# A change to a kernel

A Trainium2 kernel in raw Bass. Each change is traced through the code before it is run; then its result is given, and at the end why.

## The inputs

From the reference program:

~~~python
kernel_name = 'mk_xattn_ffn_d4_seqx_r4_2f8135'
~~~

The reference program's inputs, by name, type and shape:

~~~text
x: float32 [8, 112, 512]
ctx_2048: float32 [8, 375, 512]
mask_BxSx4224_bf0: bool [8, 112, 1056]
L0_xattn_wq: float32 [512, 512]
L0_xattn_wk: float32 [512, 512]
L0_xattn_wv: float32 [512, 512]
L0_xattn_wo: float32 [512, 512]
L0_ffn_w_gate: float32 [2048, 512]
L0_ffn_w_up: float32 [2048, 512]
L0_ffn_w_down: float32 [512, 2048]
L1_xattn_wq: float32 [512, 2048]
L1_xattn_wk: float32 [512, 512]
L1_xattn_wv: float32 [512, 512]
L1_xattn_wo: float32 [2048, 512]
L1_xattn_wk_ctx: float32 [512, 512]
L1_xattn_wv_ctx: float32 [512, 512]
L1_xattn_q_norm_w: float32 [128]
L1_xattn_k_norm_w: float32 [128]
L1_ffn_w_gate: float32 [2048, 512]
L1_ffn_w_up: float32 [2048, 512]
L1_ffn_w_down: float32 [512, 2048]
L2_xattn_Wq: float32 [512, 512]
L2_xattn_Wg: float32 [512, 512]
L2_xattn_bg: float32 [512]
L2_xattn_Wkv: float32 [1024, 512]
L2_xattn_Wo: float32 [512, 512]
L2_ffn_weight: float32 [512, 512]
L2_ffn_bias: float32 [512]
L3_xattn_wq: float32 [512, 512]
L3_xattn_bq: float32 [512]
L3_xattn_wkv: float32 [1024, 512]
L3_xattn_bkv: float32 [1024]
L3_xattn_wp: float32 [512, 512]
L3_xattn_bp: float32 [512]
L3_ffn_gate_cp: float32 [8134]
L3_ffn_up_cp: float32 [8134]
L3_ffn_down_cp: float32 [8134]
~~~

## The kernel

This version passes the check below. Parts that the changes do not touch are left out, as marked.

~~~python
from contextlib import ExitStack
import concourse.bass as bass
from concourse import mybir
F32 = mybir.dt.float32
BF16 = mybir.dt.bfloat16
ALU = mybir.AluOpType
ACT = mybir.ActivationFunctionType
AX = mybir.AxisListType.X
RADD = bass.bass_isa.ReduceOp.add
P = 128
NB, T, D = 8, 112, 512
S, SP, NS = 375, 125, 3
KT = D // P
SK = S + T
F = 2048
FT, FC = F // P, F // 512
HD, NH, NG = 128, 16, 4
HW = 32
MAGIC = 12582912.0
LN_EPS = 1e-5
NCTRL = int(F * D / 128.9)
WF = KT * F
NT = NB * T // P
# ... lines 24 to 30 left out
        self.count, self.before, last = {}, {}, {}
# ... lines 32 to 36 left out
    def wait_filled(self, eng, b, n):
        eng.wait_ge(self.sem_filled, self.count[b, n])
    def wait_drained(self, eng, b, n):
        eng.wait_ge(self.sem_drained, self.count[b, n])
# ... lines 41 to 45 left out
        self.eng, self.sem, self.n = None, sem, 0
    def on(self, eng):
        self.eng = eng
        return self
# ... lines 50 to 53 left out
class Area:
    def __init__(self, region, at=0):
        self.region, self.at = region, at
    def get(self, n, /, rows=P, dt=F32, **dims):
        words = n if dt is F32 else (n + 1) // 2
        assert self.at + words <= self.region.shape[1], (self.at + words, self.region.shape)
        v = self.region[0:rows, self.at:self.at + words]
        self.at += words
        if dt is not F32:
            v = v.bitcast(dt)
        if dims:
            names = " ".join(dims)
            v = v.rearrange(f"p ({names}) -> p {names}", **dims)
        return v
def transposes(pe, pieces, idn):
    for dst, src in pieces:
# ... lines 70 to 76 left out
def build(nc, io, out, upto=8):
    with ExitStack() as ctx:
        def sb(name, shape, dt=F32):
            return ctx.enter_context(nc.sbuf_tensor(name, shape, dt))
        def dram(name, shape, dt=F32):
            return nc.dram_tensor(name, shape, dt, kind="Internal").ap()
        sems = {}
        def sem(name):
            if name not in sems:
                sems[name] = ctx.enter_context(nc.semaphore(name))
            return sems[name]
        psum = ctx.enter_context(nc.psum_tensor("psum", [P, 8 * 512], F32))
        bank = [psum[:, i * 512:(i + 1) * 512] for i in range(8)]
        X = sb("X", [P, NB * D])
        R0 = sb("R0", [P, 24576])
        R1 = sb("R1", [P, 12288])
        WK = sb("WK", [P, 11264])
        small = sb("small", [P, 3200 // 4])
        xr = X[0:T, :].rearrange("p (b d) -> p b d", b=NB)
# ... lines 96 to 108 left out
        stats = sm.get(6)
# ... lines 110 to 115 left out
        d_kv2 = dram("d_kv2", [P, NB, KT * 132])
# ... lines 117 to 124 left out
        def rings(stage, a_banks, a_order, d_banks, d_order, o_banks=None, o_order=None, tiles=NB):
# ... lines 126 to 139 left out
        dve_chain, pool_chain = Chain(sem("dve_step")), Chain(sem("pool_step"))
# ... lines 141 to 152 stand in the diff
        def prologue_stored(eng):
            for name, count in PROLOGUE_STORES:
                eng.wait_ge(sem(name), 16 * count)
        def ln_stats(dve, link, n, b, x=None):
            k, x = sum(TILES[:n]) + b, xr[:, b, :] if x is None else x
            rows = x.shape[0]
            link(dve.bn_stats(stats[0:rows, :], x))
            dve.bn_aggr(mv[0:rows, k % 2, :], stats[0:rows, :]).then_inc(sem("variance"), 1)
        def ln_power(pool, link, n, b, rows=T):
            k = sum(TILES[:n]) + b
            pool.wait_ge(sem("variance"), k + 1)
# ... lines 164 to 169 stand in the diff
            dve.wait_ge(sem("rstd"), k + 1)
            dve.wait_ge(sem("variance"), k + 1)
            return dve.tensor_scalar(dst, x, mv[0:rows, k % 2, 0:1], rv[0:rows, k % 2, 1:2],
                                     ALU.subtract, ALU.mult)
# ... lines 174 to 182 left out
        def iterations(lags, tiles=NB):
            for i in range(tiles + lags - 1):
                yield [i - lag if 0 <= i - lag < tiles else None for lag in range(lags)]
        def pieces(i):
            at = P * i
            while at < P * (i + 1):
                b = at // T
                z = min(P * (i + 1), T * (b + 1))
                yield b, slice(at - T * b, z - T * b), slice(at - P * i, z - P * i)
                at = z
        R = Area(R0, 3 * KT * F // 2)
# ... lines 194 to 205 left out
        R = Area(R0, 3 * KT * F // 2)
        split = R.get(8 * 64 * 21, dt=BF16, s=8, t=64, m=7, i=3)
        coefT = R.get(8 * 8 * P, dt=BF16, k=8, s=8, q=P)
        W = Area(R1)
# ... lines 210 to 214 left out
        W = Area(R1)
# ... lines 216 to 594 left out
        def attention0(stage, n):
            W = Area(R1)
# ... lines 597 to 631 left out
            def sync(sp, load_next):
                context_stored(sp)
                load_ctxV(sp, 0)
                load_ctxV(sp, 1)
                for j in range(5, NB):
                    sp.dma_start(xr[:, j, :], io.x[j]).then_inc(sem("x_loaded"), 16)
                for b in range(2, NB):
                    act_ring.wait_filled(sp, b - 2, "s")
                    load_ctxT(sp, b)
                    if b < 5:
                        load_next(sp, b - 2)
                    dve_ring.wait_filled(sp, b - 2, "o")
                    load_ctxV(sp, b)
                    store_coefficients(sp, b - 2)
                for b in (NB - 2, NB - 1):
                    store_coefficients(sp, b)
# ... lines 648 to 753 left out
            def dve(dve):
# ... lines 755 to 757 left out
                for b0, b1, b2 in iterations(3):
# ... lines 759 to 784 left out
                    if b1 is not None:
                        act_ring.wait_filled(dve, b1, "s")
# ... lines 787 to 793 stand in the diff
                    ln_power(pool, link, n, b)
            return dict(load=load_weights, load_ctxT=load_ctxT, sync=sync, pe=pe, act=act, dve=dve, pool=pool)
        def ternary_ffn(stage, n, m0, qb, silu, hadamard, last_values=None):
            W = Area(R0)
# ... lines 798 to 828 left out
            else:
# ... lines 830 to 836 stand in the diff
                    sp.dma_start(v, d_w[m0 + m]).then_inc(sem(f"{stage}_weights"), 16)
                if hadamard:
                    sp.dma_start(had, io.hadamard).then_inc(sem(f"{stage}_weights"), 16)
            def sync(sp):
                if hadamard:
                    last_values(sp)
                for i in range(NT):
                    if i >= 2:
                        sp.wait_ge(sem(f"{stage}_x{i % 2}"), arrived[i - 2])
                    for b, of, to in pieces(i):
                        updates[n - 1].wait_drained(sp, b, "y")
                        sp.dma_start(xf[i][to, :], xr[of, b, :]).then_inc(sem(f"{stage}_x{i % 2}"), 16)
            def back(sp):
# ... lines 850 to 859 stand in the diff
# ... lines 860 to 889 left out
                def down(b):
                    dve_ring.wait_free(pe, b, "y")
                    for c in range(FC):
                        act_ring.wait_drained(pe, b, f"hi{c}")
                        for ft in range(4 * c, 4 * c + 4):
                            ins = pe.matmul(dve_ring.bank["y"][:, :], hiT[:, ft, :], wd[:, ft, :],
# ... lines 896 to 903 stand in the diff
# ... lines 904 to 914 left out
# ... lines 915 to 921 stand in the diff
# ... lines 922 to 928 left out
# ... lines 929 to 935 stand in the diff
# ... lines 936 to 972 left out
                else:
                    for b0, b1, b2, b3 in iterations(4, NT):
# ... lines 975 to 982 left out
                        if b1 is not None:
# ... lines 984 to 1011 stand in the diff
# ... lines 1012 to 1036 left out
                if hadamard:
                    for b0, b1, b2, b3 in iterations(4, NT):
                        for c in range(FC):
                            if b1 is not None:
                                if b2 is not None:
                                    act_ring.wait_filled(dve, b2, f"h{c}")
# ... lines 1043 to 1052 stand in the diff
                            for half_w in (0, 1):
                                act_ring.wait_drained(dve, b2, f"w{2 * half_w + 1}")
                                butterfly(w0, w1, 1, slice(half_w * 1024, half_w * 1024 + 1024))
# ... lines 1056 to 1061 stand in the diff
                                dve.wait_ge(sem(f"{stage}_ysc"), b2)
                            link(dve.tensor_reduce(hm, w1, AX, ALU.max, apply_absolute_value=True))
                            scale_of_h(b2)
                else:
                    for b0, b1, b2, b3 in iterations(4, NT):
                        if b2 is not None:
# ... lines 1068 to 1077 left out
                                dve.wait_ge(sem(f"{stage}_ysc"), b2)
# ... lines 1079 to 1093 stand in the diff
                    pool.wait_ge(sem(f"{stage}_cx"), b + 1)
# ... lines 1095 to 1109 left out
                for b0, b1, b2 in iterations(3, NT):
                    if not hadamard and b2 is not None:
                        h_scales(b2)
                    if b0 is not None:
                        x_scales(b0)
                        if b0 + 1 < NT:
# ... lines 1116 to 1128 stand in the diff
            A = Area(WK)
# ... lines 1130 to 1137 left out
            prob = A.get(3 * SK, rows=T, s=3, k=SK)
# ... lines 1139 to 1145 stand in the diff
            rq = tok[0:T, 12:24].rearrange("p (s h) -> p s h", s=3)
# ... lines 1147 to 1196 left out
            def load_early(sp, turn_over):
                turn_over(sp)
                updates[0].wait_drained(sp, NB - 1, "y")
                for kt in range(KT):
                    sp.dma_start(wq[:, kt, :], io.wq1[:, kt, :]).then_inc(sem(f"{stage}_weights"), 16)
                for a in range(4):
                    sp.dma_start(wo[:, 4 * a:4 * a + 4, :], io.wo1[:, 4 * a:4 * a + 4, :]
# ... lines 1204 to 1215 stand in the diff
                    for g in range(NG):
                        cols, k = slice(g * HD, (g + 1) * HD), NG * b + g
                        if b:
                            act_ring.wait_filled(sp, b - 1, f"s{4 * g + 3}")
                            sp.wait_ge(sem(f"{stage}_ctxK"), 16 * k)
                        sp.dma_start(kT[:, g, :], d_k1[:, b, g * S:(g + 1) * S]).then_inc(sem(f"{stage}_ctxK"), 16)
                        if b:
                            dve_ring.wait_filled(sp, b - 1, f"o{g}")
                            sp.wait_ge(sem(f"{stage}_ctxV"), 16 * k)
                        sp.dma_start(ctxV[:, :, cols], d_v1[:, b].rearrange("p (n e) -> p n e", n=NS)[:, :, cols]
                                     ).then_inc(sem(f"{stage}_ctxV"), 16)
# ... lines 1227 to 1233 stand in the diff
                    act_ring.wait_free(pe, b, name)
# ... lines 1235 to 1251 left out
                for i in range(NB + 2):
                    for g, h in slots:
# ... lines 1254 to 1279 left out
                        if h == 2 and live((i, 0)):
# ... lines 1281 to 1286 stand in the diff
                                k = turn[i, "kn"]
# ... lines 1288 to 1298 left out
                        if live((b, j)):
# ... lines 1300 to 1305 left out
                            ins = product(pe, dve_ring.bank[f"o{m}"][0:T, (j % 4) * HD:(j % 4 + 1) * HD],
                                          [(probT[0:k, j % 2, t, :], ctxV[:, t, cols] if t < NS else vnew[:, b % 2, cols])
                                           for t, (k0, k) in enumerate(KEYS)])
# ... lines 1309 to 1315 stand in the diff
                             ).then_inc(act_ring.sem_drained, 1)
# ... lines 1317 to 1322 left out
                for i in range(NB + 2):
                    for g, h in slots:
# ... lines 1325 to 1338 left out
                        if h == 2 and live((i, 0)):
                            if g == 1:
                                drain(i, "xnT", xnT)
                            if g == 2:
                                squares(i, "kn")
                            if g == 3:
                                drain(i, "kT", kTn[:, i % 2])
                                act_ring.wait_filled(act, i, "vn")
                                act.copy(vnew[:, i % 2, :], act_ring.bank["vn"][0:T, :]).then_inc(act_ring.sem_drained, 1)
# ... lines 1348 to 1364 stand in the diff
                    return v[:, a:z].unsqueeze(1).to_broadcast([T, 4, z - a])
                def rotate_first(b, name, s):
                    act_ring.wait_drained(dve, b, name)
                    dve.tensor_reduce(ss, four(sq), AX, ALU.add).then_inc(sem(f"{stage}_squares"), 1)
# ... lines 1369 to 1385 left out
                for i in range(NB + 2):
                    for g, h in slots:
# ... lines 1388 to 1407 left out
                        if live((b, j)):
# ... lines 1409 to 1412 left out
# ... lines 1413 to 1425 stand in the diff
# ... lines 1426 to 1428 left out
                        if live((b, j)):
                            if h == 1:
                                rotate_first(b, f"q{j}", sq_)
# ... lines 1432 to 1438 stand in the diff
                    link(pool.tensor_scalar(ssp, ss, 1.0 / HD / factor ** 2, 1e-6 / factor ** 2, ALU.mult, ALU.add))
                    pool.tensor_tensor(dst, ssp, neghalf[0:T, 0:4], ALU.pow).then_inc(sem(f"{stage}_norms"), 1)
                for i in range(NB + 2):
                    for g in range(NG):
# ... lines 1443 to 1445 left out
                        if g == 0 and live((i, 0)):
# ... lines 1447 to 1461 stand in the diff
# ... lines 1462 to 1519 left out
            def dve(dve, u):
                k, t = units[u]
                if t is None:
                    return
                dve.wait_ge(sem("spline_first"), u + 1)
                if k < 16:
                    mask = side[:, k % 2, t:t + 1, :].to_broadcast([P, 2, P])
                else:
                    mask = side[:, k % 2, 2 * t:2 * t + 2, :]
                dve.copy_predicated(home(k, t), mask.bitcast(mybir.dt.uint16), pieces_of(u)[1]
                                    ).then_inc(sem("spline_second"), 1)
            return dict(load_early=load_early, load=load, pe=pe, act=act, dve=dve, units=len(units),
                        whole=pieces_upto[-1])
        def attention2(stage, n):
            W = Area(R1)
# ... lines 1535 to 1538 left out
# ... lines 1539 to 1550 stand in the diff
                range(4, 8), [("q", 1), ("g", 1), ("a0", 2), ("a1", 2), ("y", 3)])
            updates.append(dve_ring)
# ... lines 1553 to 1570 stand in the diff
# ... lines 1571 to 1607 left out
                    if b3 is not None:
                        act_ring.wait_drained(pe, b3, "oT")
                        dve_ring.wait_free(pe, b3, "y")
                        product(pe, dve_ring.bank["y"][0:T, :], [(oT[:, kt, :], wo[:, kt, :]) for kt in range(KT)]
# ... lines 1612 to 1618 stand in the diff
                             ).then_inc(act_ring.sem_drained, 1)
                for i, (b0, b1, b2, b3) in enumerate(iterations(4)):
# ... lines 1621 to 1641 left out
                    spline["act"](act, 8 * i + 7)
# ... lines 1643 to 1650 stand in the diff
                        q = dve_ring.bank["q"][0:T, :]
# ... lines 1652 to 1663 stand in the diff
                            act_ring.wait_filled(dve, b1 - 1, "fqT")
                        dve.scalar_tensor_tensor(fq, q, 0.0, ex, ALU.max, ALU.add).then_inc(dve_ring.sem_drained, 1)
# ... lines 1666 to 1671 stand in the diff
                    spline["dve"](dve, 8 * i + 3)
                    spline["dve"](dve, 8 * i + 4)
                    if b2 is not None:
# ... lines 1675 to 1689 left out
                        dve_ring.wait_drained(dve, b2, "a1")
# ... lines 1691 to 1693 left out
# ... lines 1694 to 1723 stand in the diff
                        for u in range(3):
                            spline["pe"](pe, 88 + 5 * i + u)
                    if b0 is not None:
                        pe.wait_ge(sem(f"{stage}_xn"), b0 + 1)
# ... lines 1728 to 1730 left out
# ... lines 1731 to 1742 stand in the diff
# ... lines 1743 to 1747 left out
                    for u in range(3, 5):
                        spline["act"](act, 88 + 5 * b + u)
# ... lines 1750 to 1779 stand in the diff
            sq, sp_ = W.get(D, rows=T), W.get(D, rows=T)
# ... lines 1781 to 1828 left out
            def sync(sp):
                x_ready(sp, n)
                sp.dma_start(bq, io.bq3.to_broadcast([T, D])).then_inc(sem(f"{stage}_bias"), 16)
                sp.dma_start(bp, io.bp3.to_broadcast([T, D])).then_inc(sem(f"{stage}_bias"), 16)
                for b in range(NB):
                    if b >= 2:
                        s_ring.wait_filled(sp, b - 2, f"s{NH - 1}")
                    sp.dma_start(kT[:, b % 2], d_k3[:, b].rearrange("p (c k) -> p c k", c=KT)
                                 ).then_inc(sem(f"{stage}_ctxK{b % 2}"), 16)
                    if b >= 2:
# ... lines 1839 to 1844 stand in the diff
# ... lines 1845 to 1945 left out
# ... lines 1946 to 1953 stand in the diff
                    link(dve.reciprocal(rr, c))
                    link(dve.tensor_scalar(v, v, rr, MAGIC, ALU.mult, ALU.add))
                for i in range(NB + 2):
                    for kind, j, lag in steps:
                        b = i - lag
# ... lines 1959 to 1964 stand in the diff
# ... lines 1965 to 1999 left out
                        elif kind == "y":
# ... lines 2001 to 2004 left out
                            dve.tensor_tensor(xr[:, b, :], xr[:, b, :], yb, ALU.add).then_inc(out_ring.sem_drained, 1)
            def pool(pool):
                x_ready(pool, n)
# ... lines 2008 to 2014 stand in the diff
# ... lines 2015 to 2032 left out
            def sync(sp):
                for i in range(NT):
                    if i >= 2:
                        sp.wait_ge(sem(f"{stage}_x{i % 2}"), arrived[i - 2])
                    if i >= 5:
                        updates[n - 1].wait_drained(sp, NB - 2, "y")
                    for b, of, to in pieces(i):
                        updates[n - 1].wait_drained(sp, b, "y")
                        sp.dma_start(xf[i][to, :], xr[of, b, :]).then_inc(sem(f"{stage}_x{i % 2}"), 16)
                for i in range(NT):
                    dve_ring.wait_drained(sp, i, "y")
                    sp.dma_start(rows[P * i:P * (i + 1), :], xf[i]).then_inc(sem("stored"), 16)
                sp.wait_ge(sem("stored"), 16 * NT)
# ... lines 2046 to 2097 left out
                def stats(i):
                    dve.wait_ge(sem(f"{stage}_x{i % 2}"), arrived[i])
                    ln_stats(dve, link, n, i, xf[i])
# ... lines 2101 to 2127 left out
        context, spline = context_part(), spline_weights()
        stages = [attention0("att0", 0), ternary_ffn("ffn0", 1, 0, 127.0, False, False), attention1("att1", 2),
                  ternary_ffn("ffn1", 3, 3, 128.0, True, True, lambda sp: stages[2]["last_values"](sp)), attention2("att2", 4), ternary_layer("layer", 5),
                  attention3("att3", 6), spline_ffn("ffn3", 7)]
        block = ctx.enter_context(nc.Block())
        @block.sync
        def _(sp):
# ... lines 2135 to 2140 stand in the diff
                stages[2]["sync"](sp, stages[3]["load"])
            if upto > 3:
# ... lines 2143 to 2157 stand in the diff
                    sp.dma_start(out[b], xr[:, b, :]).then_inc(sem("stored"), 16)
# ... lines 2159 to 2185 left out
    first = np.minimum(np.floor(t0), NCTRL - 2).astype(np.int64)
# ... lines 2187 to 2189 left out
    first, g, step = spline_grid()
# ... lines 2191 to 2215 left out
def kernel(**inputs):
# ... lines 2217 to 2227 left out
    first, _, _ = spline_grid()
# ... lines 2229 to 2247 left out
        causal=np.triu(np.full((T, T), -1e30, f32), 1),
        cos=np.cos(angle).astype(f32), sin=np.sin(angle).astype(f32), hadamard=had.astype(f32),
# ... lines 2250 to 2259 left out
    arrays, io = {}, SimpleNamespace()
    for name, v in a.items():
        v = np.ascontiguousarray(v)
        arrays[f"in_{name}"] = v
        io.__dict__[name] = nc.dram_tensor(f"in_{name}", v.shape, mybir.dt.from_np(v.dtype), kind="ExternalInput").ap()
# ... lines 2265 to 2268 left out
~~~

## The check

Each version is built for the chip and then run in the instruction-level simulator with its race detector on. The run must end, and the outputs must be finite and agree with the reference within bounds. A version can fail by a data race, a semaphore race, a deadlock, NaN or inf, wrong values, a read of memory that it has not written, or a refusal by the build. The simulator fills memory that was never written with NaN and refuses most reads of bytes that still belong to an earlier tile.

## Change 1, to the kernel above

~~~diff
--- before.py
+++ after.py
@@ -141,12 +141,13 @@
         updates = []
         TILES = [NB, NT, NB, NT, NB, NB, NB, NT]
         def x_ready(eng, n):
+            updates[n - 1].wait_drained(eng, TILES[n - 1] - 1, "y")
+        def x_back(eng, n, b=None):
             if n in (2, 4):
-                eng.wait_ge(sem(f"{'ffn0' if n == 2 else 'ffn1'}_back"), 16 * sum(len(list(pieces(i))) for i in range(NT)))
-            elif n:
-                updates[n - 1].wait_drained(eng, NB - 1, "y")
-            else:
-                raise ValueError(n)
+                for i in range(NT):
+                    count = [at for at, _, _ in pieces(i)]
+                    if b is None or b in count:
+                        eng.wait_ge(sem(f"back{i}"), 16 * len(count) * (n // 2))
         def context_stored(eng):
             for name, count in PROLOGUE_STORES[:5]:
                 eng.wait_ge(sem(name), 16 * count)
@@ -164,6 +165,10 @@
             link(pool.tensor_scalar(rv[0:rows, k % 2, 0:1], mv[0:rows, k % 2, 1:2], 1.0, LN_EPS, ALU.mult, ALU.add))
             pool.tensor_tensor(rv[0:rows, k % 2, 1:2], rv[0:rows, k % 2, 0:1], neghalf[0:rows, 0:1],
                                ALU.pow).then_inc(sem("rstd"), 1)
+        def ln_first(dve, n, xn, done):
+            x_back(dve, n, 0)
+            ln_stats(dve, dve_chain.on(dve), n, 0)
+            ln_apply(dve, n, 0, xn).then_inc(done, 1)
         def ln_apply(dve, n, b, dst, x=None):
             k, x = sum(TILES[:n]) + b, xr[:, b, :] if x is None else x
             rows = x.shape[0]
@@ -787,7 +792,11 @@
                         link(dve.tensor_reduce(nmax, act_ring.bank["s"][0:T, 0:SK], AX, ALU.max, negate=True))
                         dve.tensor_scalar(nmax, nmax, scale, None, ALU.mult).then_inc(sem(f"{stage}_max"), 1)
                     if b2 is not None:
+                        if b2 == NB - 1:
+                            stages[n + 1]["first"](dve)
                         add_to_x(dve, dve_ring, b2)
+                    if b2 == 2:
+                        stages[2]["prepare"](dve)
             def pool(pool):
                 link = pool_chain.on(pool)
                 for b in range(NB):
@@ -830,7 +839,7 @@
                 order = [(f"g{c}", G) for c in range(3)] + [(f"hi{c}", 3) for c in range(FC)] + [("g3", G)]
             act_ring, dve_ring = rings(stage, range(5), order + [("xiT", Q)],
                                        range(5, 8), [(f"u{c}", G) for c in range(FC)] + [("y", 3)], tiles=NT)
-            updates.append(None)
+            updates.append(dve_ring)
             def load(sp, mats=range(3)):
                 for m in mats:
                     v = (wg, wu, wd)[m].rearrange("p a b -> p (a b)")
@@ -850,10 +859,8 @@
                 for i in range(NT):
                     dve_ring.wait_drained(sp, i, "y")
                     for b, of, to in pieces(i):
-                        sp.dma_start(xr[of, b, :], xf[i][to, :]).then_inc(sem(f"{stage}_back"), 16)
+                        sp.dma_start(xr[of, b, :], xf[i][to, :]).then_inc(sem(f"back{i}"), 16)
             def pe(pe):
-                x_ready(pe, n)
-                pe.wait_ge(sem(f"{stage}_weights"), 16 * (4 if hadamard else 3))
                 def gate_up(b, c):
                     act_ring.wait_drained(pe, b, "xiT")
                     for w, ring, g in ((wg, act_ring, f"g{c}"), (wu, dve_ring, f"u{c}")):
@@ -896,8 +903,11 @@
                                             start=ft == 0, stop=ft == FT - 1)
                     ins.then_inc(dve_ring.sem_filled, 1)
                 if hadamard:
-                    pe.wait_ge(sem(f"{stage}_signs"), 1)
-                    for b0, b1, b2, b3 in iterations(4, NT):
+                    for i, (b0, b1, b2, b3) in enumerate(iterations(4, NT)):
+                        if i == 1:
+                            x_ready(pe, n)
+                            pe.wait_ge(sem(f"{stage}_weights"), 16 * 4)
+                            pe.wait_ge(sem(f"{stage}_signs"), 1)
                         for c in range(FC):
                             if b2 is not None:
                                 turn_h(b2, c)
@@ -915,7 +925,10 @@
                         if b3 is not None:
                             down(b3)
                 else:
-                    for b0, b1, b2, b3 in iterations(4, NT):
+                    for i, (b0, b1, b2, b3) in enumerate(iterations(4, NT)):
+                        if i == 2:
+                            x_ready(pe, n)
+                            pe.wait_ge(sem(f"{stage}_weights"), 16 * 3)
                         for c in range(3):
                             if b2 is not None:
                                 gate_up(b2, c)
@@ -929,7 +942,6 @@
                         if b3 is not None:
                             down(b3)
             def act(act):
-                x_ready(act, n)
                 def gate(b, c):
                     act_ring.wait_filled(act, b, f"g{c}")
                     act.wait_ge(sem(f"{stage}_scales"), b + 1)
@@ -984,28 +996,32 @@
                             drain(b1, "xiT", xiT, BF16)
                         if b2 is not None:
                             scale(b2, h)
+            def stats(dve, i):
+                dve.wait_ge(sem(f"{stage}_x{i % 2}"), arrived[i])
+                ln_stats(dve, dve_chain.on(dve), n, i, xf[i])
+            def quantize_x(dve, b):
+                link = dve_chain.on(dve)
+                s = b % 4
+                link(ln_apply(dve, n, b, xn, xf[b]))
+                link(dve.tensor_reduce(amax, xn, AX, ALU.max, apply_absolute_value=True))
+                link(dve.tensor_scalar(cx[:, s:s + 1], amax, 1e-5, 1.0 / qb, ALU.max, ALU.mult))
+                dve.reciprocal(rx, cx[:, s:s + 1]).then_inc(sem(f"{stage}_cx"), 1)
+                dve.wait_ge(sem(f"{stage}_cx"), b + 1)
+                link(dve.tensor_scalar(xn, xn, rx, MAGIC, ALU.mult, ALU.add))
+                if b:
+                    act_ring.wait_filled(dve, b - 1, "xiT")
+                dve.tensor_scalar(xi, xn, -MAGIC, 127.0, ALU.add, ALU.min).then_inc(sem(f"{stage}_xi"), 1)
+            def first(dve):
+                stats(dve, 0)
+                quantize_x(dve, 0)
+                stats(dve, 1)
             def dve(dve):
                 x_ready(dve, n)
                 link = dve_chain.on(dve)
-                def stats(i):
-                    dve.wait_ge(sem(f"{stage}_x{i % 2}"), arrived[i])
-                    ln_stats(dve, link, n, i, xf[i])
-                stats(0)
                 if hadamard:
                     dve.wait_ge(sem(f"{stage}_weights"), 16 * 4)
                     dve.tensor_copy(plus_minus[:, 0, :], had)
                     dve.tensor_scalar(plus_minus[:, 1, :], had, -1.0, None, ALU.mult).then_inc(sem(f"{stage}_signs"), 1)
-                def quantize_x(b):
-                    s = b % 4
-                    link(ln_apply(dve, n, b, xn, xf[b]))
-                    link(dve.tensor_reduce(amax, xn, AX, ALU.max, apply_absolute_value=True))
-                    link(dve.tensor_scalar(cx[:, s:s + 1], amax, 1e-5, 1.0 / qb, ALU.max, ALU.mult))
-                    dve.reciprocal(rx, cx[:, s:s + 1]).then_inc(sem(f"{stage}_cx"), 1)
-                    dve.wait_ge(sem(f"{stage}_cx"), b + 1)
-                    link(dve.tensor_scalar(xn, xn, rx, MAGIC, ALU.mult, ALU.add))
-                    if b:
-                        act_ring.wait_filled(dve, b - 1, "xiT")
-                    dve.tensor_scalar(xi, xn, -MAGIC, 127.0, ALU.add, ALU.min).then_inc(sem(f"{stage}_xi"), 1)
                 def gated(b, c):
                     k = FC * b + c
                     piece = h[:, c * 512:(c + 1) * 512]
@@ -1043,10 +1059,10 @@
                                 gated(b1, c)
                         if b3 is not None:
                             quantize_h(b3)
-                        if b0 is not None:
-                            quantize_x(b0)
+                        if b0:
+                            quantize_x(dve, b0)
                             if b0 + 1 < NT:
-                                stats(b0 + 1)
+                                stats(dve, b0 + 1)
                         if b2 is not None:
                             if b2:
                                 dve.wait_ge(sem(f"{stage}_hi"), b2)
@@ -1056,6 +1072,8 @@
                             butterfly(w1, w0, 2)
                             butterfly(w0, w1, 3)
                         if b3 is not None:
+                            if b3 == NT - 1:
+                                stages[n + 1]["first"](dve)
                             update(b3)
                         if b2 is not None:
                             if b2:
@@ -1079,15 +1097,16 @@
                             link(dve.tensor_tensor(hm, hmax[:, 0:1], hmax[:, 1:2], ALU.max))
                             scale_of_h(b2)
                         if b3 is not None:
+                            if b3 == NT - 1:
+                                stages[n + 1]["first"](dve)
                             update(b3)
-                        if b0 is not None:
-                            quantize_x(b0)
+                        if b0:
+                            quantize_x(dve, b0)
                             if b0 + 1 < NT:
-                                stats(b0 + 1)
+                                stats(dve, b0 + 1)
                         if b2 is not None:
                             quantize_h(b2)
             def pool(pool):
-                x_ready(pool, n)
                 link = pool_chain.on(pool)
                 def x_scales(b):
                     s = b % 4
@@ -1116,13 +1135,13 @@
                             ln_power(pool, link, n, b0 + 1, P)
                     if hadamard and b2 is not None:
                         h_scales(b2)
-            return dict(load=load, sync=sync, back=back, pe=pe, act=act, dve=dve, pool=pool)
+            return dict(load=load, sync=sync, back=back, first=first, pe=pe, act=act, dve=dve, pool=pool)
         def attention1(stage, n):
             R = Area(R1)
             wq = R.get(WF, kt=KT, f=F)
             kT = R.get(NG * S, g=NG, k=S)
             kTn = R.get(2 * NG * T, s=2, g=NG, t=T)
-            later = R.get(T, rows=T, dt=BF16)
+            later = Area(R1, 12160).get(T, rows=T, dt=BF16)
             W = Area(R0, 12288)
             wo = W.get(WF, ft=FT, e=D)
             wk, wv = W.get(KT * D, kt=KT, e=D), W.get(KT * D, kt=KT, e=D)
@@ -1139,7 +1158,7 @@
             probT = A.get(2 * 4 * T, s=2, i=4, t=T)
             o = A.get(D, rows=T)
             oT = A.get(2 * 4 * T, s=2, h=4, t=T)
-            cos, sin, tmp = sq[:, 0:64], sq[:, 64:P], r2[:, 0:P]
+            cos, sin, tmp, causal = o[:, 0:64], o[:, 64:P], o[:, P:2 * P], o[:, 2 * P:2 * P + T]
             cq, sq_, ck, sk = (A.get(P, rows=T) for _ in range(4))
             ss, ssp = tok[0:T, 0:4], tok[0:T, 4:8]
             rk = tok[0:T, 8:12]
@@ -1204,12 +1223,14 @@
                                  ).then_inc(sem(f"{stage}_weights"), 16)
                 sp.dma_start(wk, io.wk1).then_inc(sem(f"{stage}_weights"), 16)
                 sp.dma_start(wv, io.wv1).then_inc(sem(f"{stage}_weights"), 16)
-            def sync(sp, load_next):
-                x_ready(sp, n)
-                for dst, src in ((cos, io.cos), (sin, io.sin), (r1[:, 0, 0:T], io.causal)):
+            def load_tables(sp):
+                for dst, src in ((cos, io.cos), (sin, io.sin), (causal, io.causal)):
                     sp.dma_start(dst, src).then_inc(sem(f"{stage}_tables"), 16)
                 sp.dma_start(cq, io.qnw.to_broadcast([T, P])).then_inc(sem(f"{stage}_tables"), 16)
                 sp.dma_start(ck, io.knw_row.to_broadcast([T, P])).then_inc(sem(f"{stage}_tables"), 16)
+            def sync(sp, load_next):
+                x_ready(sp, n)
+                x_back(sp, n)
                 for b in range(NB):
                     if b == 2:
                         load_next(sp)
@@ -1227,7 +1248,6 @@
             def context_at(b, g):
                 return 16 * (NG * b + g + 1) if b else 16 * NG
             def pe(pe):
-                x_ready(pe, n)
                 pe.wait_ge(sem(f"{stage}_weights"), 160)
                 def project(b, name, w):
                     act_ring.wait_drained(pe, b, "xnT")
@@ -1281,6 +1301,8 @@
                             if g == 1:
                                 pe.wait_ge(sem(f"{stage}_xn"), i + 1)
                                 turned(i, "xnT", xn)
+                                if i == 0:
+                                    x_ready(pe, n)
                             if g == 2:
                                 project(i, "kn", wk)
                             if g == 3:
@@ -1309,7 +1331,6 @@
                             if j % 4 == 3:
                                 ins.then_inc(dve_ring.sem_filled, 1)
             def act(act):
-                x_ready(act, n)
                 def drain(b, name, dst):
                     act_ring.wait_filled(act, b, name)
                     act.copy(dst, act_ring.bank[name][:, 0:4 * T].rearrange("p (h t) -> p h t", h=4)
@@ -1348,17 +1369,21 @@
                         b, j = group(i, g, -1)
                         if h == 3 and live((b, j)):
                             drain(b, f"oT{j}", oT[:, j % 2])
-            def dve(dve):
-                x_ready(dve, n)
+            def prepare(dve):
                 link = dve_chain.on(dve)
                 dve.wait_ge(sem(f"{stage}_tables"), 80)
-                link(dve.tensor_copy(later, r1[:, 0, 0:T]))
+                link(dve.tensor_copy(later, causal))
                 for c, s in ((cq, sq_), (ck, sk)):
                     link(dve.tensor_copy(tmp, c))
                     dve.scalar_tensor_tensor(s[:, 0:64], tmp[:, 64:128], -1.0, sin, ALU.mult, ALU.mult)
                     dve.tensor_tensor(s[:, 64:128], tmp[:, 0:64], sin, ALU.mult)
                     dve.tensor_tensor(c[:, 0:64], tmp[:, 0:64], cos, ALU.mult)
                     link(dve.tensor_tensor(c[:, 64:128], tmp[:, 64:128], cos, ALU.mult))
+            def first(dve):
+                ln_first(dve, n, xn, sem(f"{stage}_xn"))
+            def dve(dve):
+                x_ready(dve, n)
+                link = dve_chain.on(dve)
                 def four(v, a=0, z=P):
                     return v.rearrange("p (h e) -> p h e", h=4)[:, :, a:z]
                 def spread(v, a=0, z=P):
@@ -1413,13 +1438,15 @@
                             dve.tensor_copy(probT[0:T, j % 2, NS, :], src[0:T, NS * T:4 * T]
                                             ).then_inc(dve_ring.sem_drained, 1)
                         if (g, h) == (1, 3) and live((i - 2, 0)):
+                            if i - 2 == NB - 1:
+                                stages[n + 1]["first"](dve)
                             add_to_x(dve, dve_ring, i - 2)
                         if live((i, 0)):
-                            if (g, h) == (0, 3):
+                            if (g, h) == (0, 3) and i:
+                                x_back(dve, n, i)
                                 ln_stats(dve, link, n, i)
-                            if (g, h) == (1, 0):
-                                if i:
-                                    act_ring.wait_filled(dve, i - 1, "xnT")
+                            if (g, h) == (1, 0) and i:
+                                act_ring.wait_filled(dve, i - 1, "xnT")
                                 ln_apply(dve, n, i, xn).then_inc(sem(f"{stage}_xn"), 1)
                             if (g, h) == (2, 3):
                                 rotate_first(i, "kn", sk)
@@ -1432,7 +1459,6 @@
                             if h == 2:
                                 rotate_second(b, f"q{j}", cq)
             def pool(pool):
-                x_ready(pool, n)
                 link = pool_chain.on(pool)
                 def norms(k, dst, factor):
                     pool.wait_ge(sem(f"{stage}_squares"), k + 1)
@@ -1447,15 +1473,14 @@
                             ln_power(pool, link, n, i)
                         if g == 2 and live((i, 0)):
                             norms(turn[i, "kn"], rk, 1.0)
-            return dict(load=load_early, sync=sync, last_values=lambda sp: act_ring.wait_filled(sp, NB - 1, "vn"), pe=pe, act=act, dve=dve, pool=pool)
+            return dict(load=load_early, load_tables=load_tables, prepare=prepare, first=first, sync=sync, last_values=lambda sp: act_ring.wait_filled(sp, NB - 1, "vn"), pe=pe, act=act, dve=dve, pool=pool)
         def spline_weights():
             W = Area(R0)
             wgu = W.get(2 * WF, w=2, kt=KT, f=F)
             wd = W.get(WF, ft=FT, e=D)
             cgu = Area(R0, 16384).get(16 * 5 * P, dt=BF16, rows=84, k=16, s=5, q=P)
-            A = Area(WK, 7168)
-            cd = A.get(16 * 3 * P, dt=BF16, rows=84, k=16, s=3, q=P)
-            side = A.get(2 * 4 * P, dt=BF16, i=2, t=4, q=P)
+            cd = Area(R1, 8192).get(16 * 3 * P, dt=BF16, rows=84, k=16, s=3, q=P)
+            side = Area(WK, 10528).get(2 * 4 * P, dt=BF16, i=2, t=4, q=P)
             units = []
             for k in range(32):
                 units.append((k, None))
@@ -1539,12 +1564,13 @@
             low, ex = A.get(D, rows=T), A.get(D, rows=T)
             fq = A.get(D, rows=T)
             fqT = A.get(KT * T, kt=KT, t=T)
-            kv = A.get(2 * KT * 132, s=2, kt=KT, e=132)
             gl = A.get(D, rows=T)
             gate = A.get(2 * D, rows=T, s=2, e=D)
-            bg = A.get(D, rows=T)
             o = A.get(D, rows=T)
             oT = A.get(KT * T, kt=KT, t=T)
+            A = Area(WK, 8960)
+            bg = A.get(D, rows=T)
+            kv = A.get(2 * KT * 132, s=2, kt=KT, e=132)
             z = tok[0:T, 0:16].rearrange("p (c h) -> p c h", c=KT)
             act_ring, dve_ring = rings(
                 stage, range(2), [("fqT", 2), ("oT", 3), ("xnT", 0)],
@@ -1553,18 +1579,23 @@
             def load(sp):
                 for w, src in ((wq, io.wq2), (wg, io.wg2), (wo, io.wo2)):
                     sp.dma_start(w, src).then_inc(sem(f"{stage}_weights"), 16)
+                sp.dma_start(bg, io.bg2.to_broadcast([T, D])).then_inc(sem(f"{stage}_bias"), 16)
+                for b in range(2):
+                    load_kv(sp, b)
+            def load_kv(sp, b):
+                sp.dma_start(kv[:, b % 2], d_kv2[:, b].rearrange("p (c e) -> p c e", c=KT)
+                             ).then_inc(sem(f"{stage}_kv{b % 2}"), 16)
             def sync(sp):
-                x_ready(sp, n)
-                sp.dma_start(bg, io.bg2.to_broadcast([T, D])).then_inc(sem(f"{stage}_bias"), 16)
-                for b in range(NB):
-                    if b >= 2:
-                        dve_ring.wait_filled(sp, b - 2, "a1")
-                    sp.dma_start(kv[:, b % 2], d_kv2[:, b].rearrange("p (c e) -> p c e", c=KT)
-                                 ).then_inc(sem(f"{stage}_kv{b % 2}"), 16)
+                for b in range(2, NB):
+                    dve_ring.wait_filled(sp, b - 2, "a1")
+                    load_kv(sp, b)
+            def first(dve):
+                ln_first(dve, n, xn, sem(f"{stage}_xn"))
             def pe(pe):
-                x_ready(pe, n)
                 pe.wait_ge(sem(f"{stage}_weights"), 48)
                 for i, (b0, b1, b2, b3) in enumerate(iterations(4)):
+                    if i == 1:
+                        x_ready(pe, n)
                     spline["pe"](pe, 8 * i)
                     if b1 is not None:
                         act_ring.wait_drained(pe, b1, "xnT")
@@ -1612,7 +1643,6 @@
                                 ).then_inc(dve_ring.sem_filled, 1)
                     spline["pe"](pe, 8 * i + 7)
             def act(act):
-                x_ready(act, n)
                 def drain(b, g, dst):
                     act_ring.wait_filled(act, b, g)
                     act.copy(dst, act_ring.bank[g][:, 0:KT * T].rearrange("p (m t) -> p m t", m=KT)
@@ -1643,8 +1673,6 @@
             def dve(dve):
                 x_ready(dve, n)
                 link = dve_chain.on(dve)
-                ln_stats(dve, link, n, 0)
-                dve.wait_ge(sem(f"{stage}_bias"), 16)
                 for i, (b0, b1, b2, b3) in enumerate(iterations(4)):
                     if b1 is not None:
                         dve_ring.wait_filled(dve, b1, "q")
@@ -1652,12 +1680,12 @@
                         dve.tensor_scalar(low, q, 0.0, None, ALU.min).then_inc(sem(f"{stage}_low"), 1)
                     spline["dve"](dve, 8 * i + 0)
                     spline["dve"](dve, 8 * i + 1)
-                    if b0 is not None:
-                        if b0:
-                            act_ring.wait_filled(dve, b0 - 1, "xnT")
+                    if b0:
+                        act_ring.wait_filled(dve, b0 - 1, "xnT")
                         ln_apply(dve, n, b0, xn).then_inc(sem(f"{stage}_xn"), 1)
-                        if b0 + 1 < NB:
-                            ln_stats(dve, link, n, b0 + 1)
+                    if b0 is not None and b0 + 1 < NB:
+                        x_back(dve, n, b0 + 1)
+                        ln_stats(dve, link, n, b0 + 1)
                     if b1 is not None:
                         dve.wait_ge(sem(f"{stage}_exp"), b1 + 1)
                         if b1:
@@ -1666,6 +1694,8 @@
                         dve_ring.wait_filled(dve, b1, "g")
                         if b1:
                             dve.wait_ge(sem(f"{stage}_gate"), b1)
+                        else:
+                            dve.wait_ge(sem(f"{stage}_bias"), 16)
                         dve.tensor_tensor(gl, dve_ring.bank["g"][0:T, :], bg, ALU.add
                                           ).then_inc(dve_ring.sem_drained, 1)
                     spline["dve"](dve, 8 * i + 2)
@@ -1694,30 +1724,31 @@
                     spline["dve"](dve, 8 * i + 5)
                     spline["dve"](dve, 8 * i + 6)
                     if b3 is not None:
+                        if b3 == NB - 1:
+                            stages[n + 1]["first"](dve)
                         add_to_x(dve, dve_ring, b3)
                     spline["dve"](dve, 8 * i + 7)
             def pool(pool):
-                x_ready(pool, n)
                 link = pool_chain.on(pool)
                 for b in range(NB):
                     ln_power(pool, link, n, b)
-            return dict(load=load, sync=sync, pe=pe, act=act, dve=dve, pool=pool)
+            return dict(load=load, first=first, sync=sync, pe=pe, act=act, dve=dve, pool=pool)
         def ternary_layer(stage, n):
             w = Area(R1, 6144).get(KT * D, kt=KT, e=D)
             A = Area(WK)
             xn = A.get(D, rows=T)
             xnT = A.get(2 * KT * T, s=2, kt=KT, t=T)
-            bias = A.get(D, rows=T)
-            t = A.get(D, rows=T)
+            bias = Area(WK, 8192).get(D, rows=T)
             act_ring, dve_ring = rings(stage, range(2), [("xnT", 0)], range(4, 8), [("y", 1)])
             updates.append(dve_ring)
             def load(sp):
                 sp.dma_start(w.rearrange("p a b -> p (a b)"), d_w2).then_inc(sem(f"{stage}_weights"), 16)
-            def sync(sp):
-                x_ready(sp, n)
+            def load_bias(sp):
+                x_ready(sp, n - 1)
                 sp.dma_start(bias, io.bias2.to_broadcast([T, D])).then_inc(sem(f"{stage}_bias"), 16)
+            def first(dve):
+                ln_first(dve, n, xn, sem(f"{stage}_xn"))
             def pe(pe):
-                x_ready(pe, n)
                 pe.wait_ge(sem(f"{stage}_weights"), 16)
                 for i, (b0, b1) in enumerate(iterations(2)):
                     if i < NB:
@@ -1731,12 +1762,13 @@
                         for u in range(3, 5):
                             spline["pe"](pe, 88 + 5 * i + u)
                     if b1 is not None:
+                        if b1 == 0:
+                            x_ready(pe, n)
                         act_ring.wait_drained(pe, b1, "xnT")
                         dve_ring.wait_free(pe, b1, "y")
                         product(pe, dve_ring.bank["y"][0:T, :], [(xnT[:, b1 % 2, kt, :], w[:, kt, :]) for kt in range(KT)]
                                 ).then_inc(dve_ring.sem_filled, 1)
             def act(act):
-                x_ready(act, n)
                 for b in range(NB):
                     for u in range(3):
                         spline["act"](act, 88 + 5 * b + u)
@@ -1750,30 +1782,30 @@
             def dve(dve):
                 x_ready(dve, n)
                 link = dve_chain.on(dve)
-                ln_stats(dve, link, n, 0)
-                dve.wait_ge(sem(f"{stage}_bias"), 16)
                 for i, (b0, b1) in enumerate(iterations(2)):
                     if i < NB:
                         for u in range(3):
                             spline["dve"](dve, 88 + 5 * i + u)
-                    if b0 is not None:
-                        if b0:
-                            act_ring.wait_filled(dve, b0 - 1, "xnT")
+                    if b0:
+                        act_ring.wait_filled(dve, b0 - 1, "xnT")
                         ln_apply(dve, n, b0, xn).then_inc(sem(f"{stage}_xn"), 1)
-                        if b0 + 1 < NB:
-                            ln_stats(dve, link, n, b0 + 1)
+                    if b0 is not None and b0 + 1 < NB:
+                        ln_stats(dve, link, n, b0 + 1)
                     if i < NB:
                         for u in range(3, 5):
                             spline["dve"](dve, 88 + 5 * i + u)
                     if b1 is not None:
+                        if b1 == 0:
+                            dve.wait_ge(sem(f"{stage}_bias"), 16)
+                        if b1 == NB - 1:
+                            stages[n + 1]["first"](dve)
                         link(dve.tensor_tensor(xr[:, b1, :], xr[:, b1, :], bias, ALU.add))
                         add_to_x(dve, dve_ring, b1, ws[0:T, 6:7])
             def pool(pool):
-                x_ready(pool, n)
                 link = pool_chain.on(pool)
                 for b in range(NB):
                     ln_power(pool, link, n, b)
-            return dict(load=load, sync=sync, pe=pe, act=act, dve=dve, pool=pool)
+            return dict(load=load, load_bias=load_bias, first=first, pe=pe, act=act, dve=dve, pool=pool)
         def attention3(stage, n):
             W = Area(R1, 8192)
             wq, wp = (W.get(KT * D, dt=BF16, kt=KT, e=D) for _ in range(2))
@@ -1839,6 +1871,8 @@
                         o_ring.wait_filled(sp, b - 2, "o")
                     sp.dma_start(V[b % 2], d_v3[:, b].rearrange("p (n e) -> p n e", n=NS)
                                  ).then_inc(sem(f"{stage}_ctxV{b % 2}"), 16)
+            def first(dve):
+                ln_stats(dve, dve_chain.on(dve), n, 0)
             def pe(pe):
                 x_ready(pe, n)
                 pe.wait_ge(sem(f"{stage}_weights"), 64)
@@ -1946,8 +1980,6 @@
             def dve(dve):
                 x_ready(dve, n)
                 link = dve_chain.on(dve)
-                ln_stats(dve, link, n, 0)
-                dve.wait_ge(sem(f"{stage}_bias"), 32)
                 def scale_of(v, c):
                     link(dve.tensor_reduce(am, v, AX, ALU.max, apply_absolute_value=True))
                     link(dve.tensor_scalar(c, am, 1.0 / 127.0, 1e-8, ALU.mult, ALU.max))
@@ -1959,6 +1991,8 @@
                         if not 0 <= b < NB:
                             continue
                         if kind == "q":
+                            if b == 0:
+                                dve.wait_ge(sem(f"{stage}_bias"), 32)
                             out_ring.wait_filled(dve, b, "q")
                             link(dve.scalar_tensor_tensor(yb, out_ring.bank["q"][0:T, :], cx[:, b % 2:b % 2 + 1], sq,
                                                           ALU.mult, ALU.mult))
@@ -2008,7 +2042,7 @@
                 link = pool_chain.on(pool)
                 for b in range(NB):
                     ln_power(pool, link, n, b)
-            return dict(load=load, sync=sync, pe=pe, act=act, dve=dve, pool=pool)
+            return dict(load=load, first=first, sync=sync, pe=pe, act=act, dve=dve, pool=pool)
         def spline_ffn(stage, n):
             W = Area(R0)
             wg, wu = (W.get(WF, kt=KT, f=F) for _ in range(2))
@@ -2135,6 +2169,7 @@
             context["sync"](sp)
             stages[0]["sync"](sp, lambda sp, m: stages[1]["load"](sp, [m]))
             prologue_stored(sp)
+            stages[2]["load_tables"](sp)
             stages[2]["load"](sp, stages[1]["sync"])
             stages[1]["back"](sp)
             if upto > 2:
@@ -2143,15 +2178,19 @@
                 stages[3]["sync"](sp)
                 x_ready(sp, 3)
                 spline["load_early"](sp)
-                for n in (4, 5, 6):
+                spline["load"](sp)
+                for n in (4, 5):
                     stages[n]["load"](sp)
             if upto > 3:
                 stages[3]["back"](sp)
             for n in range(4, min(upto, 7)):
                 if n == 4:
+                    stages[5]["load_bias"](sp)
+                if n == 6:
                     x_ready(sp, n)
-                    spline["load"](sp)
-                stages[n]["sync"](sp)
+                    stages[n]["load"](sp)
+                if n != 5:
+                    stages[n]["sync"](sp)
             if upto < 8:
                 for b in range(NB):
                     updates[upto - 1].wait_drained(sp, b, "y")
~~~

### Trace

1. Hunks in order.
   - `x_ready` now waits for the preceding stage's last "y" drain. New `x_back` waits on `back0`..`back6`, and new `ln_first` does block 0's LayerNorm.
   - attention0's DVE loop calls `stages[1]["first"]` before the last update and `stages[2]["prepare"]` at the end of the pass with `b2 == 2`.
   - ternary_ffn appends its ring to `updates`, renames the back semaphore, moves its PE waits inside the loop, and moves x0 and stats into `first`.
   - attention1 moves `later` to R1 word 12160, puts cos, sin, tmp and causal in `o`, and splits out `load_tables`, `prepare` and `first`.
   - The spline moves `cd` to R1 8192 and `side` to WK 10528.
   - attention2 moves `bg` and `kv` to WK 8960, with early loads.
   - ternary_layer moves `bias` to WK 8192 and adds `load_bias`.
   - attention3 adds `first` and moves its bias wait.
   - The SP program calls `load_tables` after `prologue_stored` and moves the later loads.

2. `x_ready` and TILES: NT = 8*112/128 = 7. For n = 2 the wait is on `updates[1]`, tile 6, and ffn0 now appends a real ring there. For n = 1 it is `updates[0]`, block 7. Each list entry exists when the program closures run, so the indices hold.

3. `back{i}`: piece lists are i=0: blocks 0,1; i=1: 1,2; i=6: rows 768..895, blocks 6,7. Each tile has two pieces, so ffn0 adds 32 to each semaphore. At n = 2 the target is 16*2*1 = 32; at n = 4 it is 64. Could an ffn1 increment meet the n = 2 wait? attention1's `sync` runs `x_back(sp, n)` over all seven before the SP reaches stage 3's `back`, so ffn0's 32 are complete by then. DVE's n = 2 wait is met by them alone. The counting is sound.

4. ffn0 `first`, called in attention0 at `b2 == 7`: it waits for `arrived[0]` and `arrived[1]` on x0 and x1. Those loads need updates of blocks 0, 1 and 2, drained long before. Tiles 0 and 1 have no `i >= 2` wait. So the call itself does not need the update of block 7 that follows it. It does need the SP to get that far in its program, which depends on the next step.

5. `prepare` in attention0. The loop is `for b0, b1, b2 in iterations(3)`, and the generator yields `[i, i-1, i-2]`:
   - i=0: (0, None, None)
   - i=2: (2, 1, 0)
   - i=4: (4, 3, 2)
   - i=6: (6, 5, 4)
   - i=9: (None, None, 7)

   So the call comes at the end of i=4. It begins with `dve.wait_ge(sem(f"{stage}_tables"), 80)`.

6. Who brings `att1_tables` to 80? `load_tables` has three DMAs in its loop plus `cq` and `ck`: 5*16 = 80. The count matches. These are the DMAs formerly in attention1's `sync`. In the SP block the order is `context["sync"](sp)`, `stages[0]["sync"](...)`, `prologue_stored(sp)`, then `stages[2]["load_tables"](sp)`. The added SP line is the only call of `load_tables`.

7. Can the SP leave `stages[0]["sync"]` while DVE stands at i=4? That routine runs `for b in range(2, NB)`:
   - b=2 waits `act_ring.wait_filled(sp, 0, "s")` and `dve_ring.wait_filled(sp, 0, "o")`.
   - b=5 waits for s and o of block 3.
   - b=6 waits for block 4.
   - b=7 waits `dve_ring.wait_filled(sp, 5, "o")`.

   The SP waits sit in its one program, so every later DMA stands behind them.

8. What does "o" of block 5 need? It is the attention product over block 5's softmax. The shift for that softmax is made on DVE: `if b1 is not None: act_ring.wait_filled(dve, b1, "s")`, then `link(dve.tensor_reduce(nmax, ...))` and the increment of `att0_max`. b1 = 5 occurs at i=6. At i=4, DVE has made the maxima of blocks 0 to 3 only. ScalarE's softmax lines are left out, but an exponent that uses `nmax` for block 5 cannot precede the DVE instruction that produces it. Even block 4's maximum is at i=5, so b=6's wait on "o" of block 4 is already blocked.

9. Could an earlier DVE instruction supply it, out of program order? The Trainium skill's PSUM page states that VectorE's queue is strict FIFO, and its overview gives each engine its own instruction stream. The i=5 instructions follow the wait for 80 in that stream, so they are not reached. No other engine makes `nmax` in the printed lines.

10. The circle in values: DVE holds at `att1_tables >= 80` with the semaphore at 0. SP holds at b=6 at the latest, for want of "o" of block 4. PE cannot fill that without block 4's probabilities. Those need DVE's i=5 maximum, which stands behind the DVE wait. The transfers' speed plays no part: no table DMA has been issued at all. The previous form had no such loop, because its tables wait was in attention1's DVE program, after all eight blocks had been reduced.

11. Remaining places, briefly.
    - `later` takes 112 bf16 = 56 words at 12160, ending at 12216, inside R1's 12288.
    - `side` is 1024 bf16 = 512 words at 10528, ending at 11040, inside WK's 11264.
    - `kv` is 1056 words after `bg`'s 512 from 8960, ending exactly at 10528, where `side` starts.
    - `bias` ends at 8704, below `bg`.
    - `cd` is 16*3*128 bf16 = 3072 words at R1 8192, ending at 11264. attention3's `wq` also begins at R1 8192. Its load now comes after `x_ready(sp, 6)`, while spline units end with stage 5; the full unit list is left out.
    - The early writes of `cq`, `ck` and `o` may meet attention0's or ffn0's WK tiles. The layouts are left out, and the table DMAs are never issued in any case.

12. Weighing: the operands checked fit and are of kinds already used, so no printed line gives the build a reason to refuse. A WK or R1 overlap is possible but rests on unseen lines. The cycle of steps 7 to 10 holds on every schedule and is met in the first attention stage. The forecast is a standstill: DVE waiting for the tables, SP waiting for an attention output that DVE must first help to make.

Verdict before the run: it deadlocks (chance of passing: 4 in 100).

### Result

The version deadlocked.

~~~text
DeadlockException: Deadlock detected!
simulate(): machine quiescent with 33 timeline(s) still parked — deadlock:
  core 0 I-11150: parked on SemWait { wait: SyncWait { sync_type: semaphore, id: 106, ant_name: Some("act_filled"), wait_mode: sem_ge_imm, wait_value: Some(28), wait_reg: None }, receive_overhead_ns: 8 }
  core 0 I-14404: parked on SemWait { wait: SyncWait { sync_type: semaphore, id: 151, ant_name: Some("att1_tables"), wait_mode: sem_ge_imm, wait_value: Some(80), wait_reg: None }, receive_overhead_ns: 7 }
[cut]
~~~

## Trying a fix

Steps 5 to 10 found this fault: the parked wait `att1_tables` >= 80 is the first line of `prepare`, called at `b2 == 2`. The `act_filled` >= 28 line is another parked waiter; the rest is cut. `prepare` has to follow the SP's progress to `load_tables`.

~~~diff
--- before.py
+++ after.py
@@ -796,5 +796,5 @@
                             stages[n + 1]["first"](dve)
                         add_to_x(dve, dve_ring, b2)
-                    if b2 == 2:
+                    if b2 == NB - 1:
                         stages[2]["prepare"](dve)
             def pool(pool):
~~~

At `b2 == NB - 1` all maxima are made, and ffn0's `first`, called earlier in that pass, already waits for x loads that the SP issues after `load_tables`. The tables wait therefore adds no new cycle. Risks remain in left-out lines: `o`, `cq` and their neighbours may overlap WK tiles of attention0 or ffn0, and the earlier `spline["load"]` may hold the SP. The chosen offsets suggest that room was planned, so a pass is likelier than not. Chance of passing: 74 in 100.

The patched version failed with a data race.

~~~text
RaceCondition: Single-core race (core 0)
WRITE(R1) without proper synchronization with prior op READ(R1) that updates back2 to 16, but this WRITE only waited on back2 >= 0. The prior op is SDMA packets on HWDGE queue of SP (qSPDynamicHW) engines 0,1,2,3,4,5,6,7,8,9,10,11,12,13,14,15 (#168 on engine 0).
Prior Instruction I-347 :  SP DMACopy wait:S[dve_drained]>=51 out=[dt.float32@X_set+132096:[[4096, 80], [1, 512]]] in=[dt.float32@R1_set+9216:[[12288, 80], [1, 512]]] queue=qSPDynamicHW mode=Copy oob_is_err=True cce_op=AluOpType.bypass single_packet=False ant_dge_precooked=False  update:S[back2]+=16
Current Instruction I-11434 : ACT TensorCopy wait:S[act_filled]>=125 out=[dt.float32@R1_set+9692:[[12288, 128], [1, 448]]] in=[dt.float32@psum_set+1536:[[4096, 128], [1, 448]]]  update:S[act_drained]++1
~~~

### A second try, on top of the first

The first fault is gone: no deadlock is reported, and a race that it hid now shows. I-347 is the SP's `back` DMA, reading `xf[2]` at R1 9216 to 9727 and updating `back2`. I-11434 is ScalarE's copy to R1 9692 to 10139. In attention1 `wq` takes 8192 words and `kT` 4 * 375 = 1500, so 9692 is `kTn[:, 0]`: the copy is `drain(i, "kT", kTn[:, i % 2])`. Before the change `x_ready(act, n)` waited for every ffn0 store. The change dropped it and gave `x_back(sp, n)` only to the SP, which guards `kT` but not `kTn`. ScalarE needs the same wait before its first `kT` drain; there the `xnT` drain stays early. No other printed ScalarE write shows this overlap.

~~~diff
--- before.py
+++ after.py
@@ -1364,4 +1364,6 @@
                                 squares(i, "kn")
                             if g == 3:
+                                if i == 0:
+                                    x_back(act, n)
                                 drain(i, "kT", kTn[:, i % 2])
                                 act_ring.wait_filled(act, i, "vn")
~~~

`x_back(act, n)` waits for 32 on all seven semaphores, so every ffn0 store has finished reading `xf` before `kTn` is written. ffn1 adds to them only after attention1, so the count holds. The SP's stores wait for ffn0's DVE updates, not for this drain, so no cycle arises. The risk is a further overlap of the early loads, such as `cd` at R1 8192 during ffn1, whose tile places are left out. Chance of passing: 71 in 100.

The patched version passed the check.

The passing run, not made on a chip, shows that the two patches together end the standstill and the race. `prepare` now stands in attention0's last pass, and ScalarE's first `kT` drain waits for the stores of all seven tiles. "first line of `prepare`" is false: `link = dve_chain.on(dve)` precedes the wait. Moving `prepare` is one remedy; issuing the tables earlier in the SP's program is another, if the left-out layouts leave their places free then. The SP was not the only engine given `x_back`: DVE got it block by block, but for block 0 that wait covers `back0` alone, so it does not order the first `kT` drain after the read of `xf[2]`. The forecasts on free room were guesses at left-out lines.

## Why change 1 failed

The deadlock rule comes from program order, and the Trainium skill's statement that VectorE's queue is strict FIFO agrees: a wait must not stand in front of work that its own producer needs. A chip would hang too. The race's rule is that a write over a DMA's source must be ordered after that DMA's read. For a ScalarE write the full count of the DMA's completion semaphore gives that order, waited for by ScalarE itself or by an engine whose later signal ScalarE waits for; the skill's DMA page gives that semaphore as the ordering available.

The trace in hindsight. The forecast of a deadlock was right, decided by steps 5 to 10. Step 8 rested on left-out softmax lines, and step 10's "SP holds at b=6" is not proved: the printed message gives neither the engine nor the block. The trace did not examine the waits removed from ScalarE in attention1. The race hid there, behind the deadlock, and the patched version adds `x_back(act, n)`. Step 11 checked the new places but not `kTn` against the back DMAs' source.

To carry over. When a consumer's preparation moves into an earlier stage, find where the issuing engine's program starts the DMAs it waits for, and check that none of that engine's preceding waits needs work placed after the moved wait. When a stage's opening wait is removed from an engine, check each of that engine's reads and writes against the work that the wait covered.
